# A change to a kernel

A Trainium2 kernel in raw Bass. Each change is traced through the code before it is run; then its result is given, and at the end why.

## The inputs

From the reference program:

~~~python
kernel_name = 'mk_gnn_resnorm_d4_gnn_r16_3f6014'
~~~

The reference program's inputs, by name, type and shape:

~~~text
x: float32 [1875, 256]
src: int32 [60000]
dst: int32 [60000]
edge_type_2: int32 [60000]
edge_type_8: int32 [60000]
L0_gnn_conv_weights: float32 [8, 4, 256, 64]
L0_gnn_attn_l: float32 [8, 4, 64]
L0_gnn_attn_r: float32 [8, 4, 64]
L0_gnn_h_bias: float32 [256]
L1_gnn_W_rel: float32 [2, 256, 256]
L1_gnn_b_rel: float32 [2, 256]
L1_gnn_W_ih: float32 [1024, 256]
L1_gnn_b_ih: float32 [1024]
L1_gnn_b_hh: float32 [1024]
L1_gnn_W1: float32 [128, 256]
L1_gnn_b1: float32 [128]
L1_gnn_W2: float32 [128, 128]
L1_gnn_b2: float32 [128]
L1_gnn_W3: float32 [256, 128]
L1_gnn_b3: float32 [256]
L2_gnn_W_proj1: float32 [256, 256]
L2_gnn_b_proj1: float32 [256]
L2_gnn_W_l1: float32 [256, 256]
L2_gnn_b_l1: float32 [256]
L2_gnn_W_r1: float32 [256, 256]
L2_gnn_W_proj2: float32 [256, 256]
L2_gnn_b_proj2: float32 [256]
L2_gnn_W_l2: float32 [256, 256]
L2_gnn_b_l2: float32 [256]
L2_gnn_W_r2: float32 [256, 256]
L3_gnn_weight: float32 [256, 256]
L3_gnn_attn_l: float32 [4, 64]
L3_gnn_attn_r: float32 [4, 64]
~~~

## The kernel

This version passes the check below. Parts that the changes do not touch are left out, as marked.

~~~python
import concourse.bass as bass
from concourse import mybir
from contextlib import ExitStack
F32 = mybir.dt.float32
F16 = mybir.dt.float16
BF16 = mybir.dt.bfloat16
I32 = mybir.dt.int32
SP, DVE, PE = mybir.EngineType.SP, mybir.EngineType.DVE, mybir.EngineType.PE
U16 = mybir.dt.uint16
ALU = mybir.AluOpType
ACT = mybir.ActivationFunctionType
AX = mybir.AxisListType
N = 1875
E = 60000
D = 256
P = 128
NT = -(-N // P)
NP = NT * P
NLAST = N - (NT - 1) * P
H = 4
HD = D // H
R8 = 8
R2 = 2
GR = 4
EP = GR * P * P
TILES = -(-E // P)
WIN = 16
WINS = -(-N // WIN)
NW = WINS * WIN
STEPS = E // P + WINS
SH = NT
KW = WIN * SH
# ... lines 33 to 35 left out
Q = 4 * P
FW = D + H
PG = 4
NG = P // PG
OPG = PG // 2 + 1
AU = 32
AS = 8
A_N = (STEPS - AS) // AU
TABS_AT = 10
NFS = 8
SC = -(-STEPS // P)
SFULL = SC - 1
GTAIL = -(-(STEPS - SFULL * P) // PG)
KOW = PG * SC * P
assert SFULL * P <= 512 and PG * P <= 512 and PG * SC * 3 * H <= 512
GB = 7
# ... lines 52 to 54 left out
GA = 4
NPL, NPB = 2 * NSLOT, 2 * NGB
def part_tiles(m):
    lo = GB * (m // 2) + GA * (m % 2)
    return lo, lo + (GB - GA if m % 2 else GA)
def part_landed(m):
    lo, hi = part_tiles(m)
    return 16 * (hi - lo) * (m // NPL + 1)
GC_UP, GC_DOWN = 5, 4
GC_ER, GC_ET = GC_UP * (NG - 1) // GC_DOWN, SC
LINE = 4
# ... lines 66 to 69 left out
assert STEPS % 2 == 0 and AU % 2 == 0 and KW * WINS < OPACK
# ... lines 71 to 79 left out
CW = NW // 4
CN = 3 * P
NC = NP // CN
STRIDE = -(-STEPS // LINE) * LINE
A_SLO, A_KEY, A_DJ, A_IDX, A_WS, A_WI, A_IOT = (STRIDE * i for i in range(7))
A_SEL = 7 * STRIDE
# ... lines 86 to 90 left out
A_XT0 = A_W0 + 2 * R8 * D
# ... lines 92 to 95 left out
A_OHT = A_KO + 2048
A_ERW = A_OHT + 2048
A_ERS = A_ERW + WINS * 3 * H // 2
A_OH = A_OHT
A_SK = A_OH + AS * (P // 2 + KW)
A_EV = A_ERS
# ... lines 102 to 105 left out
A_FA = A_ERS
A_CIN, A_CRF, A_CRB = A_SLO, A_WS, A_WS + Q
A_FL = A_DJ
A_NF, A_NL, A_NB = A_SEL + GB * FW, A_F, A_ERS + P * SC * H
# ... lines 110 to 117 left out
assert A_SK + 2 * AU <= A_ERS and GB * FW <= GR * STEPS
# ... lines 119 to 124 left out
A_WT = A_CH + 2 * NW
A_REM = A_WT + 12 * D
A_BI = A_REM + D
A_END = A_BI + 4 * D
# ... lines 129 to 132 left out
assert A_CNT + NW <= A_CH and A_B1 + R2 * NT * MW <= A_WT and A_B1 + 12 * CN <= A_CNT
SPAN = (2048 + 1 - (P - 1)) // P - 1
assert A_FS + NFS * 2 * FW <= A_END and A_BA + H * Q <= A_FA and A_FA + H * Q <= A_NB and A_NB + Q <= A_END and A_NF + Q <= A_NL and A_CRB + Q <= A_X + (NT - 1) * D and A_CH + 14 * D <= A_WT and A_CIN + 2 * Q <= A_FL and A_FL + 2 * Q <= A_WS and A_ERS + P * SC * H <= A_END and A_KO + 3 * KOW // 2 <= A_ERW
def build(nc, rec, x, xT, edge0, w0, a0l, a0r, cols, hrow, wrel, brow, wih, w1, w2, w3, b3, wp1, bp1, wl1, bl1, wr1, wp2, bp2, wl2, bl2, wr2,
          wt3, a3l, a3r, out):
    ctx = ExitStack()
    with ctx:
        sb = lambda n, s, d: ctx.enter_context(nc.sbuf_tensor(n, s, d))
        sem = lambda n: ctx.enter_context(nc.semaphore(n))
        feat_t = nc.dram_tensor("feat_table", (NP * R8, FW), F32).ap()
        rows_t = nc.dram_tensor("edge_rows", (P, TILES * FW), F32).ap()
        er_t = nc.dram_tensor("er_table", (NP * R8, H), F32).ap()
        xt_t = nc.dram_tensor("xt_table", (NP, D + 2 * H), F32).ap()
        sorted_t = nc.dram_tensor("sorted_records", (EP, 4), I32).ap()
        al_t = nc.dram_tensor("al_table", (NP, H), F32).ap()
        AR = sb("arena", [P, A_END], F32)
        ADJ = sb("adjacency", [P, R2, NW * SH], U16)
# ... lines 150 to 156 left out
        pcol = sb("pcol", [P, GR], F32)
        w16col = sb("w16col", [P, 1], F32)
        cnt = sb("cnt", [P, 4], F32)
        GI = sb("gather_idx", [P, 2, GB], I32)
        TCOL = sb("step_tile", [P, SC], F32)
# ... lines 162 to 166 left out
        E3 = sb("edge_ends", [P, 2, NT], I32)
        S3 = sb("scores3", [P, 3, NT * H], F32)
        SC16 = sb("edge_cols", [P, 2, H * GR], F32)
        SCOL = sb("step_times_128", [P, SC], F32)
        NXT = sb("next_tile", [P, GR, 4], I32)
        FLG = sb("unsorted_flag", [P, 1], I32)
        FLF = sb("unsorted_count", [P, 3], F32)
        RD = sb("lane_ends", [P, 2, GR * H], F32)
        BANKS = ctx.enter_context(nc.psum_tensor("bank", [P, 8 * 512], F32))
        PS = [BANKS[:, 512 * i:512 * (i + 1)] for i in range(8)]
        def ar(off, *dims, dt=None):
# ... lines 178 to 180 left out
            v = AR[:, off:off + n]
# ... lines 182 to 186 left out
        EARLY = ADJ[:, :, :].rearrange("p r k -> p (r k)").bitcast(F32)
        RL = EARLY[:, 0:4 * Q].bitcast(I32)
        RLv = RL.rearrange("p (n f) -> p n f", f=4)
        LI = EARLY[:, 4 * Q:5 * Q].bitcast(I32)
        LJ = EARLY[:, 5 * Q:6 * Q].bitcast(I32)
        IDm = EARLY[:, 7 * Q:8 * Q]
        AT = EARLY[:, 8 * Q:8 * Q + 4 * Q * 2].rearrange("p (a n) -> p a n", a=2)
        TMP = EARLY[:, 16 * Q:20 * Q]
        VL = EARLY[:, 20 * Q:20 * Q + 128].rearrange("p (k n) -> p k n", k=2)
        ELS = EARLY[:, 21 * Q:21 * Q + NT * 64].rearrange("p (t n) -> p t n", n=64)
        SB0 = 24 * Q
        DT = EARLY[:, SB0:SB0 + Q]
        DLO, DHI = EARLY[:, SB0 + Q:SB0 + 2 * Q], EARLY[:, SB0 + 2 * Q:SB0 + 3 * Q]
        RT = EARLY[:, SB0 + 3 * Q:SB0 + 7 * Q].bitcast(I32)
        LD = EARLY[:, SB0 + 7 * Q:SB0 + 8 * Q]
        OL, OLT, DGc, TRI, TRIT, JNK = (EARLY[:, SB0 + 8 * Q + P * j:SB0 + 8 * Q + P * (j + 1)] for j in range(6))
        JNK4 = EARLY[:, SB0 + 11 * Q:SB0 + 12 * Q]
        HI16 = EARLY[:, SB0 + 10 * Q:SB0 + 10 * Q + 16]
        CUR = EARLY[:, SB0 + 10 * Q + 16:SB0 + 10 * Q + 32]
        TOT = EARLY[:, SB0 + 10 * Q + 32:SB0 + 10 * Q + 48]
        RNK = EARLY[:, SB0 + 10 * Q + 48:SB0 + 10 * Q + 52]
        POS = EARLY[:, SB0 + 10 * Q + 52:SB0 + 10 * Q + 53].bitcast(I32)
        RS4 = EARLY[:, SB0 + 10 * Q + 56:SB0 + 10 * Q + 60].bitcast(I32)
        NTL = GR * P
        CMR = EARLY[:, SB0:SB0 + Q].bitcast(F16)[:, 0:RSTEPS]
        WSR = EARLY[:, SB0 + Q:SB0 + Q + RSTEPS]
        IDR = EARLY[:, SB0 + 2 * Q:SB0 + 2 * Q + RSTEPS]
        IDI = EARLY[:, SB0 + 3 * Q:SB0 + 3 * Q + RSTEPS].bitcast(I32)
        SELR = EARLY[:, 53 * Q:53 * Q + GR * RSTEPS // 2].bitcast(F16).rearrange("p (g s) -> p g s", g=GR)
        SEL16 = EARLY[:, 50 * Q:50 * Q + GR * STEPS // 2].bitcast(F16).rearrange("p (g s) -> p g s", g=GR)
        FL16 = EARLY[:, SB0 + 4 * Q:SB0 + 4 * Q + 3 * Q // 2].bitcast(F16).rearrange("p (f n) -> p f n", f=3)
        SLO, KEY, DJ, IDX, WS, IOT = (ar(o, STEPS) for o in (A_SLO, A_KEY, A_DJ, A_IDX, A_WS, A_IOT))
        OFF = ar(A_WI, STEPS // 2).bitcast(I32)
        WSI = ar(A_WS, STEPS).bitcast(I32)
        WSI2 = WSI.rearrange("p (n k) -> p n k", k=2)
        SEL = ar(A_SEL, GR, STEPS)
        Fl = ar(A_F, 4, Q)
        DST = Fl[:, 2, :].rearrange("p (g e) -> p g e", g=GR)
        SUM = ar(A_SUM, Q, H)
        AL = ar(A_AL, Q, H)
        DJR = ar(A_DJR, RSTEPS)
        RTAB = ar(A_TB, RSTEPS).bitcast(I32)
        HB = ar(A_HB, D)
        OHR = ar(A_OR, ORING, RG * P)
# ... lines 231 to 239 stand in the diff
        W0 = ar(A_W0, 2, R8 * D)
        XT0 = ar(A_XT0, 2, NP)
        FS = ar(A_FS, NFS, 2 * FW).rearrange("p k (r d) -> p k r d", d=FW)
        IE = ar(A_IE, Q).bitcast(I32)
# ... lines 244 to 251 stand in the diff
        FL = ar(A_FL, 2, Q)
        NF, NL, NB, CRF, CRB = (ar(o, Q)[0:H, :] for o in (A_NF, A_NL, A_NB, A_CRF, A_CRB))
        CIF, CIB = (ar(A_CIN + Q * j, Q)[0:H, :] for j in range(2))
        UNR = EARLY[0:H, 43 * Q:44 * Q]
        FB, FBf = ar(A_FB, RRING, FW), ar(A_FB, RRING * FW)
        SK = ar(A_SK, 2, AU)
        SLO_KEY = ar(A_SLO, 2, STRIDE)
        X, XT = ar(A_X, NT, D), ar(A_XT, 2, NP)
        B1, B2 = ar(A_B1, NT, D), ar(A_B2, NT, D)
        MT = [AR[:, A_B1 + MW * i:A_B1 + MW * (i + 1)] for i in range(R2 * NT)]
        CNTS = ar(A_CNT, NW)
        def parts(i):
            return [MT[i].bitcast(BF16)[:, D * q:D * (q + 1)] for q in range(3)]
        WIDE = [AR[:, A_B1 + D * i:A_B1 + D * (i + 1)] for i in range(R2 * NT)]
        def chunk(at, k, wide):
            if wide:
                return AR[:, at[1] + k * NW:at[1] + (k + 1) * NW]
            return AR[:, at[0] + k * NW // 2:at[0] + (k + 1) * NW // 2].bitcast(F16)
        REM = ar(A_REM, D)
        CH1, CH2 = (A_XT + 2 * NP - NW, A_B1 + R2 * NT * D), (A_CH, A_CH)
        CNTX = ar(A_XT, NW)
# ... lines 273 to 277 left out
        CH = ar(A_CH, 2, NW)
# ... lines 279 to 283 left out
        WT3 = ar(A_WT, 2, D + 2 * H)
        A3 = ar(A_WT + 528, 2, D)
        TMP3 = ar(A_WT + 1040, D)
        BROW = [ar(A_BI, 4 * D), ar(A_CH + 10 * D, 4 * D)]
        BPF = [AR[:, A_BI + 2 * D * j:A_BI + 2 * D * (j + 1)].bitcast(BF16) for j in range(2)]
        BP, BP2 = (f.rearrange("p (b n) -> p b n", n=D) for f in BPF)
        BSPLIT = [[AR[:, o + 2 * D * j:o + 2 * D * (j + 1)].bitcast(BF16) for j in range(3)] + [AR[:, o + 6 * D:o + (10 - k) * D]]
                  for k, o in ((1, A_WT + 1024), (0, A_CH))]
        GT = ar(A_B1, 6, CN)
        CC, HN, X1, X2 = ar(A_B1 + 6 * CN, 2, CN), ar(A_B1 + 8 * CN, 2, CN), ar(A_B1 + 10 * CN, CN), ar(A_B1 + 11 * CN, CN)
        names = """bias_ready turn_cols kb_mm ld_rec ld_w0 ld_xt ld_at ld_e3 consts fields idx_mm idx_ev vl_done tab_mm tab_ev tab_st feat_mm
            feat_ev diag_done bc_mm sel_free collected cmp_done ws_mm selr_ready djr_mm sel_ready fld_mm fld_ev steps_done a_oh a_mm a_ev a_add
            pool_link lane_mm lane_ev flags_in flags_mm tail_ready tail_mm cin_ready cin_mm exp_ready exp_done
            alpha_ready als_mm als_ev r_oh r_wgt r_mm ld_hb ld_x ld_bc ld_wt1 ht_ready ht_add
# ... lines 298 to 304 stand in the diff
        g_done = [sem(f"scores_gathered{i}") for i in range(NPL)]
        row_dma = [sem(f"row_buffer_moved{i}") for i in range(NRB)]
        fs_all = [16 * len(range(k, 4 * NT, NFS)) for k in range(NFS)]
        g3 = [sem(f"rows_gathered{i}") for i in range(len(GROUPS))]
        parts_all = [fs_all[k] + (16 * ((NPB + NPL - 1 - k) // NPL) if k < NPL else 0) for k in range(NRB)]
        REL = S3.rearrange("p a b -> p (a b)")[0:1, 0:RBLK - NRB].bitcast(I32)
        def offsets(engine, step, n, most, table=OFF):
            return nc.values_load_multi_w_load_instructions(
                table[0:1, bass.ds(step, n)],
                engines=[engine], min_val=0, max_val=most,
                skip_runtime_bounds_check_because="window and tile numbers of the walk stay in range for any sorted edges")[1]
        def kc_total(n):
            return PG // 2 * n + min(n, GTAIL)
        def xt_bank(n, q):
# ... lines 319 to 321 left out
        def _(sp):
# ... lines 323 to 327 left out
            sp.dma_start(AT[:, 0, :], a0l.broadcast_to([P, R8 * D])).then_inc(s["ld_at"], 16)
            sp.dma_start(AT[:, 1, :], a0r.broadcast_to([P, R8 * D])).then_inc(s["ld_at"], 16)
# ... lines 330 to 332 left out
            sp.wait_ge(s["flag_ready"], 1)
# ... lines 334 to 337 left out
            ftr = feat_t.rearrange("(t p r) d -> t p r d", p=P, r=R8)
            def store_scores():
                sp.wait_ge(s["tab_ev"], 2)
                sp.dma_start(er_t.rearrange("(t p r) h -> p t (r h)", p=P, r=R8), ELS[:, :, 32:64]).then_inc(s["er_st"], 16)
# ... lines 342 to 349 left out
            for m in range(NPB):
                k = m % NPL
                lo, hi = part_tiles(m)
                sp.wait_ge(g_done[k], part_landed(m))
                sp.dma_start(rows_b[:, lo:hi, :], PLACE[k]).then_inc(row_dma[k], 16)
# ... lines 355 to 413 left out
        def _(pool):
# ... lines 415 to 429 left out
            g.iota(pcol[:, :], pattern=[[P, GR]], base=0, channel_multiplier=1, allow_small_or_imprecise_dtypes=True)
            g.iota(w16col[:, :], pattern=[[0, 1]], base=0, channel_multiplier=WIN, allow_small_or_imprecise_dtypes=True)\
             .then_inc(s["consts"], 1)
            pool.wait_ge(s["flag_ready"], 1)
            unsorted = pool.value_load(FLG[0:1, 0:1], min_val=0, max_val=EP)
            with pool.If(unsorted >= 1):
                g.memset(TRI, 1.0).then_inc(s["srt_t"], 1)
                g.memset(TRIT, 1.0).then_inc(s["srt_t"], 1)
                pool.wait_ge(s["srt_t"], 2)
                g.affine_select(out=TRI, in_=TRI, compare_op=ALU.is_gt, fill=0.0, base=0,
                                pattern=[[-1, P]], channel_multiplier=1)
                g.affine_select(out=TRIT, in_=TRIT, compare_op=ALU.is_gt, fill=0.0, base=0,
                                pattern=[[1, P]], channel_multiplier=-1).then_inc(s["srt_tv"], 1)
                with pool.Fori(0, NTL) as i:
                    pool.wait_ge(s["srt_e"], i + 1)
                    pool.sem_inc(s["pool_gate"], 1)
                    g.indirect_dma_start(out=sorted_t, out_offset=bass.IndirectOffsetOnAxis(ap=POS, axis=0),
                                         in_=RS4, in_offset=None).then_inc(s["srt_put"], 16)
                pool.wait_ge(s["srt_put"], 16 * NTL)
# ... lines 449 to 455 stand in the diff
                pool.wait_ge(row_dma[k], fs_all[k])
            pool.wait_ge(s["sel_free"], 1)
            for m in range(NPB):
                k = m % NPL
                if m >= NPL:
                    pool.wait_ge(row_dma[k], fs_all[k] + 16 * (m // NPL))
                    pool.wait_ge(s["collected"], m - NPL + 1)
                lo, hi = part_tiles(m)
                for t in range(lo, hi):
                    g.indirect_dma_start(out=PLACE[k][:, t - lo, :], out_offset=None, in_=feat_t,
                                         in_offset=bass.IndirectOffsetOnAxis(ap=IE[:, t:t + 1], axis=0))\
                     .then_inc(g_done[k], 16)
            pool.wait_ge(s["ld_e3"], 16)
            pool.wait_ge(s["t_st"], 32 * len(GROUPS))
            for t in range(NT):
                g.indirect_dma_start(out=AG3[:, t, :], out_offset=None, in_=al_t,
                                     in_offset=bass.IndirectOffsetOnAxis(ap=E3[:, 0, t:t + 1], axis=0)).then_inc(g3[t // 4], 16)
                g.indirect_dma_start(out=G3[:, t, :], out_offset=None, in_=xt_t,
                                     in_offset=bass.IndirectOffsetOnAxis(ap=E3[:, 1, t:t + 1], axis=0)).then_inc(g3[t // 4], 16)
        @block.scalar
        def _(act):
# ... lines 477 to 479 left out
                a.activation(FS[:, k, :, D:FW], ELS[:, i // 4, 8 * c:8 * c + 8].rearrange("p (r h) -> p r h", h=H), ACT.Copy).then_inc(s["tab_st"], 1)
            for i in range(NT * 4):
                if i == NFS:
                    act.wait_ge(s["tab_ev"], 2)
                    for j in range(NFS):
                        row_scores(j)
                act.wait_ge(s["feat_mm"], i + 1)
                if i >= NFS:
                    act.wait_ge(row_dma[i % NFS], 16 * (i // NFS))
                a.activation(FS[:, i % NFS, :, 0:D], PS[i % 4][:, :].rearrange("p (r d) -> p r d", d=D), ACT.Copy).then_inc(s["feat_ev"], 1)
                if i >= NFS:
                    row_scores(i)
            def collect(m):
                lo, hi = part_tiles(m)
# ... lines 494 to 500 stand in the diff
            for k in range(NFS):
                act.wait_ge(row_dma[k], fs_all[k])
            act.wait_ge(s["feat_mm"], NT * 4)
            act.wait_ge(s["er_st"], 16)
            act.wait_ge(s["erw_ready"], 1)
            for g in range(NG):
                if g >= 3:
                    act.wait_ge(s["er_mm"], g - 2)
                for j in range(PG // 2, PG):
                    act.wait_ge(s["kb_mm"], PG * g + j + 1)
                    a.activation(KO[g % 3][:, 512 * j:512 * j + SFULL * P], PS[j][:, 0:SFULL * P], ACT.Copy).then_inc(s["kc_ev"], 1)
                if g < GTAIL:
                    a.activation(KO[g % 3][:, PG * 512:PG * 512 + PG * P], PS[6 + g % 2][:, 0:PG * P], ACT.Copy)\
                     .then_inc(s["kc_ev"], 1)
# ... lines 515 to 517 left out
            act.wait_ge(s["er_mm"], NG)
            for c in range(SC):
                act.wait_ge(s["et_mm"], c + 1)
                if c >= 2:
                    act.wait_ge(s["sc_mm"], c - 1)
                n = min(P, STEPS - P * c)
                a.activation(ET[0:n, c % 2, :], PS[4 + c % 2][0:n, :], ACT.Copy).then_inc(s["et_ev"], 1)
                z = Z0 + (ZN - Z0) // SC * c
                cleared = zero(z, z + (ZN - Z0) // SC if c < SC - 1 else ZN)
# ... lines 527 to 566 left out
            act.wait_ge(s["flag_ready"], 2)
# ... lines 568 to 675 left out
        def _(dve):
            v = nc.vector
            chain = [0]
            def link(ins):
                chain[0] += 1
                ins.then_inc(s["dve_link"], 1)
                dve.wait_ge(s["dve_link"], chain[0])
            LDv = LD.rearrange("p (g e) -> p g e", g=GR)
            LIf = EARLY[:, 7 * Q:8 * Q].rearrange("p (g e) -> p g e", g=GR)
            def sort_records():
# ... lines 686 to 693 left out
                DTi = JNK4.bitcast(I32)
# ... lines 695 to 701 left out
                with dve.Fori(0, NTL) as i:
                    v.tensor_scalar(OL, iota128[:, :], DLO[:, bass.ds(i, 1)], None, ALU.is_equal)
                    v.tensor_scalar(HI16, iota16[:, :], DHI[:, bass.ds(i, 1)], None, ALU.is_equal).then_inc(s["srt_oh"], 1)
# ... lines 705 to 712 left out
                slink(v.tensor_tensor(JNK[:, 16:32], JNK[:, 16:32], TOT, ALU.subtract))
# ... lines 714 to 718 left out
                with dve.Fori(0, NTL) as i:
                    col = bass.ds(i, 1)
                    v.tensor_scalar(OL, iota128[:, :], DLO[:, col], None, ALU.is_equal)
                    v.tensor_scalar(HI16, iota16[:, :], DHI[:, col], None, ALU.is_equal)
# ... lines 723 to 725 left out
                    v.tensor_scalar(JNK, PS[1][:, 0:P], DT[:, col], None, ALU.is_equal).then_inc(s["srt_link"], 1)
# ... lines 727 to 735 left out
                    v.tensor_copy(RS4, RT[:, bass.ds(i * 4, 4)])
# ... lines 737 to 746 left out
            v.tensor_reduce(FLF[:, 0:1], LIf.rearrange("p g e -> p (g e)"), AX.X, ALU.add).then_inc(s["flag_cmp"], 1)
            dve.wait_ge(s["flag_mm"], 1)
            v.tensor_copy(FLG[:, 0:1], PS[0][:, 0:1]).then_inc(s["flag_ready"], 1)
            dve.wait_ge(s["flag_ready"], 1)
# ... lines 751 to 756 left out
            v.scalar_tensor_tensor(Fl[:, 1, :], RLv[:, :, 2], float(KW), LJ, ALU.mult, ALU.add)
            v.tensor_copy(Fl[:, 2, :], RLv[:, :, 1])
            link(v.scalar_tensor_tensor(IDm, RLv[:, :, 1], float(R8), RLv[:, :, 3], ALU.mult, ALU.add))
            dve.wait_ge(s["consts"], 1)
            for g in range(GR):
                v.tensor_scalar(LKEY[:, g, P:P + 1], pcol[:, g:g + 1], float(P), None, ALU.mult)
# ... lines 763 to 766 left out
            v.scalar_tensor_tensor(Fl[:, 3, :], RLv[:, :, 0], float(R8), RLv[:, :, 3], ALU.mult, ALU.add)\
# ... lines 768 to 781 left out
                last = v.tensor_scalar(DG[:, P * g:P * (g + 1)], ident[:, :], DST[:, g, P - 1:P], None, ALU.mult)
            last.then_inc(s["diag_done"], 1)
            dve.wait_ge(s["tab_mm"], 1)
            v.tensor_copy(ELS[:, 0:8, :].rearrange("p t n -> p (t n)"), PS[6][:, :]).then_inc(s["tab_ev"], 1)
            v.tensor_copy(ELS[:, 8:NT, :].rearrange("p t n -> p (t n)"), PS[7][:, 0:(NT - 8) * 64]).then_inc(s["tab_ev"], 1)
            dve.wait_ge(s["bc_mm"], 1)
            link(v.tensor_scalar(TMP[:, 0:Q], PS[4][:, :], w16col[:, 0:1], 0.0, ALU.is_lt, ALU.add, accum_out=cnt[:, 0:1]))
            link(v.tensor_scalar(TMP[:, 0:Q], PS[4][:, :], LKEY[:, 0, P:P + 1], 0.0, ALU.is_lt, ALU.add, accum_out=cnt[:, 2:3]))
            v.tensor_tensor(cnt[:, 1:2], cnt[:, 0:1], pcol[:, 0:1], ALU.add)
            link(v.tensor_tensor(cnt[:, 3:4], cnt[:, 2:3], pcol[:, 0:1], ALU.add))
            v.tensor_scalar(CMR, IOT[:, 0:RSTEPS], cnt[:, 3:4], None, ALU.is_ge)
            CMP = TMP[:, 0:STEPS // 2 + 1].bitcast(F16)[:, 0:STEPS]
            v.tensor_scalar(CMP, IOT, cnt[:, 1:2], None, ALU.is_ge).then_inc(s["cmp_done"], 1)
            dve.wait_ge(s["ws_mm"], 1)
# ... lines 796 to 805 stand in the diff
            for g in range(GR):
                v.tensor_scalar(SEL16[:, g, :], TMP[:, 1024:1024 + STEPS], pcol[:, g:g + 1], None, ALU.is_equal)
            v.tensor_copy(FL16.rearrange("p f n -> p (f n)"), Fl[:, 0:3, :].rearrange("p f n -> p (f n)")).then_inc(s["sel_ready"], 1)
            dve.wait_ge(s["fld_mm"], 1)
            v.tensor_copy(SLO[:, 0:512], PS[4][:, :])
            v.tensor_copy(SLO[:, 512:STEPS], PS[5][:, 0:STEPS - 512]).then_inc(s["fld_ev"], 1)
            dve.wait_ge(s["fld_mm"], 2)
            v.scalar_tensor_tensor(DJ[:, 0:512], WS[:, 0:512], -float(WIN), PS[6][:, :], ALU.mult, ALU.add)
            v.scalar_tensor_tensor(DJ[:, 512:STEPS], WS[:, 512:STEPS], -float(WIN), PS[7][:, 0:STEPS - 512], ALU.mult, ALU.add)\
             .then_inc(s["fld_ev"], 1)
            dve.wait_ge(s["fld_ev"], 2)
            link(v.tensor_scalar(TMP[:, 0:STEPS], DJ, 0.0, 1e6, ALU.is_lt, ALU.mult))
            link(v.tensor_scalar(TMP[:, 1024:1024 + STEPS], DJ, float(WIN - 1), 1e6, ALU.is_gt, ALU.mult))
            link(v.tensor_tensor(KEY, TMP[:, 0:STEPS], TMP[:, 1024:1024 + STEPS], ALU.add))
            link(v.scalar_tensor_tensor(KEY, DJ, float(SH), KEY, ALU.mult, ALU.add))
            dve.wait_ge(s["fld_mm"], 3)
            v.tensor_tensor(KEY[:, 0:512], KEY[:, 0:512], PS[4][:, :], ALU.add)
            v.tensor_tensor(KEY[:, 512:STEPS], KEY[:, 512:STEPS], PS[5][:, 0:STEPS - 512], ALU.add)
            link(v.tensor_tensor(IDR, IOT[:, 0:RSTEPS], WSR, ALU.subtract))
            v.tensor_copy(IDI, IDR)
            for g in range(GR):
                last = v.tensor_scalar(SELR[:, g, :], IDR, pcol[:, g:g + 1], None, ALU.is_equal)
            last.then_inc(s["selr_ready"], 1)
            dve.wait_ge(s["selr_ready"], 1)
# ... lines 830 to 835 stand in the diff
                n = min(P, STEPS - P * c)
                dve.wait_ge(s["key_mm"], c + 1)
                v.tensor_scalar(TCOL[0:n, c:c + 1], PS[6 + c % 2][0:n, P:P + 1], 1.0 / P, None, ALU.mult)
                if n < P:
                    v.memset(KEY16[:, c, :], -1.0)
                    link(v.memset(TMP[:, 0:1], 0.0))
                v.tensor_scalar(KEY16[0:n, c, :], PS[6 + c % 2][0:n, 0:P], SCOL[0:n, c:c + 1], None, ALU.subtract)\
                 .then_inc(s["key_ev"], 1)
# ... lines 844 to 849 stand in the diff
            v.memset(sameb[:, :, P - 1], 0.0)
            link(v.tensor_tensor(sameb[:, :, 0:P - 1], DST[:, :, 0:P - 1], DST[:, :, 1:P], ALU.is_equal))
            v.tensor_scalar(FL.rearrange("p f n -> p (f n)"), FL.rearrange("p f n -> p (f n)"), -1.0, BIG, ALU.add, ALU.mult)
            for j, e in enumerate((0, P - 1)):
                for h in range(H):
                    last = v.tensor_copy(RD[:, j, :].rearrange("p (g h) -> p g h", h=H)[:, :, h], DST[:, :, e])
            last.then_inc(s["flags_in"], 1)
            dve.wait_ge(s["flags_mm"], 1)
            D0R, D1R = PS[4][0:H, :], PS[5][0:H, :]
            link(v.tensor_copy(UNR, D0R))
            link(v.tensor_copy(REL, D0R[0:1, RB:RB * (RBLK - NRB + 1):RB]))
            link(v.tensor_single_scalar(REL, REL, 7, ALU.arith_shift_right))
            v.tensor_tensor(REL, REL, iota480[0:1, RB:RB * (RBLK - NRB + 1):RB], ALU.add)
            v.memset(FLF[:, 2:3], 0.0)
            link(v.tensor_tensor(NF[:, 0:TILES - SPAN], UNR[:, 0:TILES - SPAN], D1R[:, SPAN:TILES], ALU.is_equal))
            link(v.tensor_reduce(FLF[0:H, 2:3], NF[:, 0:TILES - SPAN], AX.X, ALU.max))
            v.memset(NL[:, 0:1], 0.0)
            link(v.tensor_tensor(NL[:, 1:Q], UNR[:, 1:Q], D1R[:, 0:Q - 1], ALU.is_equal))
            link(v.tensor_tensor(UNR, UNR, D1R, ALU.is_equal))
            link(v.tensor_tensor(NF, UNR, NL, ALU.mult))
            v.tensor_scalar(NF, NF, -1.0, BIG, ALU.add, ALU.mult).then_inc(s["flag_cmp"], 1)
            def rest_of_links(k):
                if k == 0:
                    v.memset(NB[:, Q - 1:Q], 0.0)
                    link(v.tensor_tensor(NB[:, 0:Q - 1], UNR[:, 0:Q - 1], NL[:, 1:Q], ALU.mult))
# ... lines 875 to 891 stand in the diff
                    v.tensor_scalar(KO[g % 3][:, 512 * j:512 * j + SFULL * P], PS[j][:, 0:SFULL * P], pcol[:, 0:1], None, ALU.is_equal)\
                     .then_inc(s["oht"], 1)
                dve.wait_ge(s["kc_ev"], kc_total(g + 1))
                half = KO[g % 3][:, PG // 2 * 512:KOW if g < GTAIL else PG * SFULL * P]
                v.tensor_scalar(half, half, pcol[:, 0:1], None, ALU.is_equal).then_inc(s["oht"], 1)
            def sum_parts(g):
                dve.wait_ge(s["er_mm"], g + 1)
                n = PG * SC
                v.tensor_reduce(ERSf[:, n * H * g:n * H * (g + 1)],
                                PS[4 + g % 2][:, 0:n * 3 * H].rearrange("p (s q h) -> p s h q", q=3, h=H), AX.X, ALU.add)\
                 .then_inc(s["er_red"], 1)
            for g in range(NG):
                compare(g)
                if g:
# ... lines 906 to 909 left out
            for c in range(SC):
                n = min(P, STEPS - P * c)
                if c >= 2:
                    dve.wait_ge(s["sc_mm"], c - 1)
                v.tensor_scalar(SELT[0:n, c % 2, :], IOT[0:n, 0:Q], TCOL[0:n, c:c + 1], None, ALU.is_equal).then_inc(s["selt"], 1)
            link(v.tensor_scalar(WSI, WS, float(KW), None, ALU.mult))
            link(v.tensor_single_scalar(OFF, WSI2[:, :, 1], 15, ALU.logical_shift_left))
            link(v.tensor_tensor(OFF, OFF, WSI2[:, :, 0], ALU.bitwise_or))
            def pair_offsets(step, n):
                low = KW * (WINS - 1)
                pairs = offsets(DVE, step, n // 2, low * (OPACK + 1))
                at = []
                for pair in pairs:
                    for half in (pair & (OPACK - 1), pair >> 15):
                        at.append(nc.s_assert_within(half, 0, low, skip_runtime_bounds_check_because="a window's number times its width"))
                return at
            def onehots(st, lo, key):
                v.tensor_scalar(OHS[st % AS], iota128[:, :], lo, None, ALU.is_equal)
                v.tensor_scalar(OHK[st % AS], iota480[:, :], key, None, ALU.is_equal).then_inc(s["a_oh"], 1)
            def add_step(i, st, off):
                dve.wait_ge(s["a_ev"], i * AU + (st + 1))
                dve.wait_ge(s["a_add"], i * AU + (st + 1))
                dst = ADJ[:, :, bass.ds(off, KW)]
# ... lines 933 to 938 left out
            with dve.Fori(0, A_N) as i:
                offs = pair_offsets(i * (AU // 2), AU)
                dve.wait_ge(s["a_oh"], i * AU + AS)
                v.tensor_copy(SK, SLO_KEY[:, :, bass.ds(i * AU + AS, AU)]).then_inc(s["turn_cols"], 1)
                dve.wait_ge(s["turn_cols"], i + 1)
                for u in range(AU):
                    add_step(i, u, offs[u])
                    onehots(AS + u, SK[:, 0, u:u + 1], SK[:, 1, u:u + 1])
            offs = pair_offsets(A_N * AU // 2, STEPS - A_N * AU)
            for st in range(A_N * AU, STEPS):
                add_step(0, st, offs[st - A_N * AU])
# ... lines 950 to 957 left out
            def scan(dst, src, back, ops, heads, lo, hi):
                rev = (lambda ap: ap[:, ::-1]) if back else (lambda ap: ap)
                for h in heads:
                    ins = v.tensor_tensor_scan(rev(dst[:, h, P * lo:P * hi]), rev(FL[:, back, P * lo:P * hi]),
                                               rev(src[:, h, P * lo:P * hi]), -BIG if ops[0] == ALU.add else 0.0, *ops)
# ... lines 963 to 980 left out
            for lo, hi in ((0, G_EARLY), (G_EARLY, GR)):
                dve.wait_ge(s["lane_ev"], hi)
                part = S[:, :, P * lo:P * hi]
                link(v.scalar_tensor_tensor(part, part, 0.2, part, ALU.mult, ALU.max))
                forward = scan(FA, S, 0, (ALU.add, ALU.max), range(H), lo, hi)
                if hi == GR:
                    forward.then_inc(s["tail_ready"], 1)
                backward = scan(BA, S, 1, (ALU.add, ALU.max), range(H), lo, hi)
            backward.then_inc(s["tail_ready"], 1)
            segment_totals(0, ALU.add, ALU.max, -BIG)
            for h in range(H):
                v.tensor_tensor(S[:, h, :], S[:, h, :], BA[:, h, :], ALU.subtract).then_inc(s["exp_ready"], 1)
# ... lines 993 to 1010 left out
            def places(i):
# ... lines 1012 to 1014 left out
                v.tensor_tensor(OHR[:, i % ORING, 0:n * P].rearrange("p (s j) -> p s j", j=P),
                                iota128[:, :].rearrange("p (a j) -> p a j", a=1).to_broadcast([P, n, P]),
                                DJR[:, RG * i:RG * i + n].rearrange("p (s a) -> p s a", a=1).to_broadcast([P, n, P]),
                                ALU.is_equal).then_inc(s["r_oh"], 1)
# ... lines 1019 to 1027 left out
            def bias_parts(n, k):
                row = lambda ap: ap[0:3, 0:n * D]
                part = lambda q: ident[0:3, q:q + 1]
                hi, mid, lo, rem = BSPLIT[k]
                link(v.tensor_copy(row(hi), row(BROW[k])))
                link(v.tensor_tensor(row(rem), row(BROW[k]), row(hi), ALU.subtract))
                link(v.tensor_copy(row(mid), row(rem)))
                link(v.tensor_tensor(row(lo), row(rem), row(mid), ALU.subtract))
                link(v.tensor_scalar(row(BPF[k]), row(hi), part(0), None, ALU.mult))
                link(v.scalar_tensor_tensor(row(BPF[k]), row(mid), part(1), row(BPF[k]), ALU.mult, ALU.add))
                v.scalar_tensor_tensor(row(BPF[k]), row(lo), part(2), row(BPF[k]), ALU.mult, ALU.add).then_inc(s["bias_ready"], 1)
# ... lines 1039 to 1048 left out
            def normalise(n, t0, t1):
                dve.wait_ge(s["std_ready"], n)
                link(v.reciprocal(RS[:, t0:t1], RS[:, t0:t1]))
                for t in range(t0, t1):
                    ins = v.tensor_scalar(X[:, t, :], X[:, t, :], MV[:, t, 0:1], RS[:, t:t + 1], ALU.subtract, ALU.mult)
# ... lines 1054 to 1063 left out
            dve.wait_ge(s["flag_ready"], 2)
# ... lines 1065 to 1082 left out
            def rest(n, slot, bank, done, before):
                hi, mid, lo = parts(slot)
# ... lines 1085 to 1087 left out
                link(v.scalar_tensor_tensor(REM, PS[bank][:, 0:D], 0.0, hi, ALU.max, ALU.subtract))
                link(v.tensor_copy(mid, REM))
                v.tensor_tensor(lo, REM, mid, ALU.subtract).then_inc(done, 1)
# ... lines 1091 to 1094 left out
            with dve.If(large < 1):
                for n in range(R2 * NT):
                    rest(n, n, 4 + n % 3, s["m_ev"], n)
# ... lines 1098 to 1102 left out
            def agg_evac(dst, total):
# ... lines 1104 to 1106 left out
                v.memset(dst[:, :, NW:NP], 0.0).then_inc(s["agg_evd"], 1)
# ... lines 1108 to 1116 left out
            lastn = NW - (NT - 1) * P
# ... lines 1118 to 1161 left out
            for u in range(2):
                with dve.If(large < 1):
                    for t in range(NT):
                        rest(R2 * NT + u * NT + t, t, t % 4, s["p_ev"], u * NT + t)
# ... lines 1166 to 1207 left out
            for q, (t0, t1) in enumerate(GROUPS):
# ... lines 1209 to 1215 left out
                v.tensor_tensor(sc, sc, wide(m3, n), ALU.subtract).then_inc(s["s3_ready"], 1)
# ... lines 1217 to 1240 left out
                for t in range(t0, t1):
                    ins = v.tensor_scalar(X[:, t, :], X[:, t, :], MV[:, t, 0:1], RS[:, t:t + 1], ALU.subtract, ALU.mult)
                ins.then_inc(s["ln_done"], 1)
        @block.tensor
        def _(pe):
# ... lines 1246 to 1248 left out
            pe.wait_ge(s["flag_cmp"], 1)
            mm(PS[0][:, 0:1], ones[:, :], FLF[:, 0:1], start=True, stop=True).then_inc(s["flag_mm"], 1)
            pe.wait_ge(s["flag_ready"], 1)
# ... lines 1252 to 1293 left out
            def select(lhs, b0):
                for (bank, lo, hi) in ((b0, 0, 512), (b0 + 1, 512, STEPS)):
                    for g in range(GR):
                        ins = mm(PS[bank][:, 0:hi - lo], lhs(g), SEL16[:, g, lo:hi], start=(g == 0), stop=(g == GR - 1))
# ... lines 1298 to 1304 left out
            def step_keys(c):
                pe.wait_ge(s["fld_ev"], 2)
                if c >= 2:
                    pe.wait_ge(s["key_ev"], c - 1)
                n = min(P, STEPS - P * c)
                for g in range(GR):
                    ins = mm(PS[6 + c % 2][0:n, 0:P + 1], SEL[:, g, P * c:P * c + n], LKEY[:, g, :],
                             start=(g == 0), stop=(g == GR - 1))
                ins.then_inc(s["key_mm"], 1)
            def row_places():
                pe.wait_ge(s["selr_ready"], 1)
                pe.wait_ge(s["steps_done"], 1)
                for g in range(GR):
                    ins = mm(PS[4][:, 0:RSTEPS], FL16[:, 2, P * g:P * (g + 1)], SELR[:, g, :], start=(g == 0), stop=(g == GR - 1))
# ... lines 1319 to 1325 stand in the diff
            for i in range(4 * NT):
                if i in between:
                    between[i]()
                t, c = i // 4, i % 4
                if i >= 4:
                    pe.wait_ge(s["feat_ev"], i - 3)
                for k in range(2):
                    ins = mm(PS[c][:, :], XT0[:, k, P * t:P * (t + 1)], W0[:, k, 512 * c:512 * (c + 1)],
                             start=(k == 0), stop=(k == 1))
                ins.then_inc(s["feat_mm"], 1)
            pe.wait_ge(s["flags_in"], 1)
            for j in range(2):
                for g in range(GR):
                    ins = tr(PS[4 + j][0:H, P * g:P * (g + 1)], RD[:, j, H * g:H * (g + 1)], ident[:, :])
            ins.then_inc(s["flags_mm"], 1)
            pe.wait_ge(s["flag_cmp"], 2)
# ... lines 1342 to 1347 stand in the diff
                for j in range(PG):
                    if g and j < PG // 2:
                        pe.wait_ge(s["oht"], OPG * (g - 1) + j + 1)
                    elif g:
                        pe.wait_ge(s["kc_ev"], kc_total(g - 1) + j - PG // 2 + 1)
                    if j == 0 and g >= 2:
                        pe.wait_ge(s["kc_ev"], kc_total(g - 1))
                    p = PG * g + j
                    row = ident16[:, p:p + 1].to_broadcast([P, P])
                    ins = mm(PS[j][:, 0:SFULL * P], row, KEY16[:, 0:SFULL, :].rearrange("p c e -> p (c e)"), start=True, stop=True)
                    if g < GTAIL:
# ... lines 1359 to 1365 stand in the diff
                for j in range(PG):
                    for c in range(SC if g < GTAIL else SFULL):
# ... lines 1368 to 1374 stand in the diff
                if g + 1 < NG:
                    broadcast_keys(g + 1)
                er_group(g)
            pe.wait_ge(s["er_red"], NG)
            def step_transposes(c):
                n = min(P, STEPS - P * c)
                if c >= 2:
                    pe.wait_ge(s["et_ev"], c - 1)
                for h in range(H):
                    ins = tr(PS[4 + c % 2][0:n, P * h:P * (h + 1)], ERS[:, 0:n, c, h], ident[:, :])
                ins.then_inc(s["et_mm"], 1)
            step_transposes(0)
            for c in range(SC):
                if c + 1 < SC:
                    step_transposes(c + 1)
                n = min(P, STEPS - P * c)
                pe.wait_ge(s["et_ev"], c + 1)
                pe.wait_ge(s["selt"], c + 1)
                for g in range(GR):
                    ins = mm(PS[g][:, :], SELT[0:n, c % 2, P * g:P * (g + 1)], ET[0:n, c % 2, :], start=(c == 0), stop=False)
                ins.then_inc(s["sc_mm"], 1)
# ... lines 1396 to 1418 left out
            for n in range(2):
                for i, (src, e, bank) in enumerate(((FA, P - 1, 5), (BA, 0, 4))):
                    ends = src.rearrange("p h (g e) -> p h g e", g=GR)[:, :, :, e]
# ... lines 1422 to 1430 left out
            pe.wait_ge(s["flag_ready"], 2)
            large = pe.value_load(FLG[0:1, 0:1], min_val=0, max_val=P)
            def bias_rows(t):
                mm(BANKS[:, D * t:D * (t + 1)], ones[0:1, :], HB[0:1, :], start=(t % 2 == 0), stop=False, skip_group_check=True)
# ... lines 1435 to 1447 left out
            for st in range(RSTEPS):
                if st % RK == 0:
                    places = offsets(PE, st, min(RK, RSTEPS - st), (RRING - 1) * FW * PACK + (NT - 1) * D, RTAB)
# ... lines 1451 to 1455 left out
                mm(BANKS[:, bass.ds(out_at, D)], OHR[:, (st // RG) % ORING, P * (st % RG):P * (st % RG + 1)],
                   FBf[:, bass.ds(places[st % RK] >> 12, D)], start=False, stop=False, skip_group_check=True).then_inc(s["r_mm"], 1)
            def transpose_x(n, q, src, ready, before):
# ... lines 1459 to 1461 left out
                for k in range(2):
                    for j in range(min(4, NT - 4 * q)):
                        ins = tr(PS[xt_bank(n, q) + k][:, P * j:P * (j + 1)], src[:, 4 * q + j, P * k:P * (k + 1)], ident[:, :])
# ... lines 1465 to 1532 left out
            for t in range(NT):
                w = min(P, NW - P * t)
# ... lines 1535 to 1613 left out
def layout(i):
# ... lines 1615 to 1619 left out
    rec[:E, 0] = g["src"]
# ... lines 1621 to 1630 left out
    return [
        ("rec", rec), ("x", c(g["x"])), ("xT", xT), ("edge0", c(np.stack([g["src"][:NP], g["dst"][:NP]]).reshape(2, NT, P).transpose(2, 0, 1))),
        ("w0", c(g["L0_gnn_conv_weights"].transpose(2, 0, 1, 3).reshape(D, R8 * D))),
# ... lines 1634 to 1657 left out
~~~

## The check

Each version is built for the chip and then run in the instruction-level simulator with its race detector on. The run must end, and the outputs must be finite and agree with the reference within bounds. A version can fail by a data race, a semaphore race, a deadlock, NaN or inf, wrong values, a read of memory that it has not written, or a refusal by the build. The simulator fills memory that was never written with NaN and refuses most reads of bytes that still belong to an earlier tile. The race detector takes semaphore waits and drains, with what follows from them, as order. Queue order serves between TensorE's matmuls and transposes, except in the row-tile case below; on another engine it does not order a compute instruction's write after an earlier compute instruction's read, whatever the distance. It also counts as data races, when nothing orders them, two engines on one PSUM bank and 32-partition quadrant, reads included; two matmuls from different row tiles of one tiling mode into one bank and quadrant; and two Pool instructions in which different Q7 cores both read or both write the same 16 partitions, the cores being counted from each operand's start partition. A wait on an engine's compute instruction covers its earlier compute instructions. Most reads of SBUF or PSUM bytes last written under another tensor's name are refused, padding included.

## Change 1, to the kernel above

~~~diff
--- before.py
+++ after.py
@@ -231,9 +231,12 @@
         DG = EARLY[:, 43 * Q:44 * Q]
         LKEY = EARLY[:, 44 * Q:44 * Q + GR * (P + 1)].rearrange("p (g e) -> p g e", g=GR)
         KEY16 = EARLY[:, 47 * Q:47 * Q + SC * P // 2].bitcast(F16).rearrange("p (c e) -> p c e", e=P)
-        OFFP = EARLY[:, 45 * Q + 8:45 * Q + 8 + P * SC].bitcast(I32)
-        ERF = EARLY[:, 48 * Q:48 * Q + WINS * H].rearrange("p (w h) -> p w h", h=H)
-        ERG = EARLY[:, 49 * Q:49 * Q + WINS * H].rearrange("p (w h) -> p w h", h=H)
+        ERT = EARLY[0:WINS, 48 * Q:49 * Q]
+        ERH = EARLY[0:WINS, 49 * Q:50 * Q].rearrange("p (h c) -> p h c", h=H)
+        SELW = EARLY[:, 4 * Q:4 * Q + STEPS]
+        ERR = EARLY[:, 8 * Q:8 * Q + H * STRIDE].rearrange("p (h s) -> p h s", h=H)
+        ERS3 = EARLY[:, 36 * Q:36 * Q + 3 * H * STRIDE // 2].bitcast(BF16)
+        ERQ, ERK = ERS3.rearrange("p (q h s) -> p q h s", q=3, h=H), ERS3.rearrange("p (k s) -> p k s", k=3 * H)
         OHS = [AR[:, A_OH + k * (P // 2 + KW):A_OH + k * (P // 2 + KW) + P // 2].bitcast(F16) for k in range(AS)]
         OHK = [AR[:, A_OH + k * (P // 2 + KW) + P // 2:A_OH + (k + 1) * (P // 2 + KW)].bitcast(F16) for k in range(AS)]
         EV = [AR[:, A_EV + k * KW:A_EV + (k + 1) * KW].bitcast(U16).rearrange("p (r k) -> p r k", r=R2) for k in range(AS)]
@@ -244,8 +247,6 @@
         SLOT = [ar(o, GB, FW) for o in (A_RING, A_RING + GB * FW, A_SEL)]
         PLACE = [SLOT[k // 2][:, GA:GB, :] if k % 2 else SLOT[k // 2][:, 0:GA, :] for k in range(NPL)]
         KO = [AR[:, A_KO + k * KOW // 2:A_KO + (k + 1) * KOW // 2].bitcast(F16) for k in range(3)]
-        ERW = AR[:, A_ERW:A_ERS].bitcast(BF16)
-        ERWv = ERW.rearrange("p (w q h) -> p w q h", q=3, h=H)
         ERS, ERSf = AR[:, A_ERS:A_ERS + P * SC * H].rearrange("p (a c h) -> p a c h", c=SC, h=H), ar(A_ERS, P * SC * H)
         ET, SELT = ar(A_ET, 2, 4 * P), ar(A_SELT, 2, 4 * P)
         S, FA, BA = ar(A_S, H, Q), ar(A_FA, H, Q), ar(A_BA, H, Q)
@@ -298,7 +299,7 @@
             var_ready std_ready ln_done xt_mm xt_eva xt_evd h_mm h_ev m_mm m_ev chunk_ready chunk_used agg_eva
             agg_evd gate_mm gate_ev c_ready tc_ready hn_ready x1_mm x1_ev x2_mm x2_ev x3_mm x3_add ld_b2 ld_wt2 ld_wt3
             p_mm p_ev hi_ready cnt_red cnt_mm big_mm o_mm o_ready nrm_done h_ready pool_gate vl3_done t_mm t_ev t_st key_mm
-            key_ev er_st er_ld erw_ready kc_ev oht er_mm er_red et_mm et_ev selt sc_mm flag_cmp flag_mm
+            key_ev er_st er_ld ers_in ers_mm ers_ev erw_ready kc_ev oht er_mm er_red et_mm et_ev selt sc_mm flag_cmp flag_mm
             flag_ready srt_oh srt_hist srt_add srt_pre srt_a srt_b srt_c srt_d srt_e srt_put srt_link
             srt_in srt_t srt_tv ld_sorted s3_ready s3_exp out_st dve_link""".split()
         s = {n: sem(n) for n in names}
@@ -449,7 +450,7 @@
                 pool.dma_start(RL.rearrange("p (g n) -> p g n", g=GR),
                                sorted_t.rearrange("(g t e) f -> t g (e f)", g=GR, t=P)).then_inc(s["ld_sorted"], 16)
             pool.wait_ge(s["er_st"], 16)
-            pool.dma_start(ERF, er_t[0:NW * R8, :].rearrange("(w c) h -> c w h", c=P)).then_inc(s["er_ld"], 16)
+            pool.dma_start(ERT, er_t[0:NW * R8, :].rearrange("(w c) h -> w (c h)", c=P)).then_inc(s["er_ld"], 16)
             g.memset(SUM[:, TILES:Q, :], 0.0).then_inc(s["pool_link"], 1)
             pool.wait_ge(s["idx_ev"], 1)
             for k in range(NFS):
@@ -494,7 +495,7 @@
                 act.wait_ge(g_done[m % NPL], part_landed(m))
                 a.activation(SUM[:, lo:hi, :], PLACE[m % NPL][:, :, D:FW], ACT.Copy).then_inc(s["collected"], 1)
             ZN = NW * SH * R2 // 2
-            Z0 = 44 * Q
+            Z0 = 36 * Q
             ZW = Z0 // NG
             def zero(lo, hi):
                 return a.activation(EARLY[:, lo:hi], ones[:, 0:1].to_broadcast([P, hi - lo]), ACT.Copy, scale=0.0)
@@ -796,10 +797,7 @@
             v.tensor_scalar(WS[:, 0:512], PS[5][:, :], 1.0, None, ALU.subtract)
             v.tensor_scalar(WS[:, 512:STEPS], PS[6][:, 0:STEPS - 512], 1.0, None, ALU.subtract)
             link(v.tensor_scalar(WSR, PS[7][:, 0:RSTEPS], 1.0, None, ALU.subtract))
-            link(v.memset(OFFP, 0))
-            for c in range(SC):
-                n = min(P, STEPS - P * c)
-                v.tensor_scalar(OFFP.rearrange("p (a c) -> p a c", c=SC)[:, 0:n, c], WS[:, P * c:P * c + n], float(3 * H), None, ALU.mult)
+            v.tensor_scalar(SELW, WS, pcol[:, 0:1], None, ALU.is_equal)
             link(v.tensor_tensor(TMP[:, 1024:1024 + STEPS], IOT, WS, ALU.subtract))
             for g in range(GR):
                 v.tensor_scalar(SEL[:, g, :], TMP[:, 1024:1024 + STEPS], pcol[:, g:g + 1], None, ALU.is_equal)
@@ -830,6 +828,9 @@
             link(v.tensor_single_scalar(IDI, IDI, RRING - 1, ALU.bitwise_and))
             link(v.tensor_scalar(WSR, WSR, float(D), None, ALU.mult))
             v.scalar_tensor_tensor(RTAB, IDI, float(FW * PACK), WSR, ALU.mult, ALU.add).then_inc(s["steps_done"], 1)
+            v.memset(ERQ[:, :, :, STEPS:STRIDE], 0.0)
+            dve.wait_ge(s["er_ld"], 16)
+            v.tensor_copy(ERH, ERT.rearrange("p (c h) -> p h c", h=H)).then_inc(s["ers_in"], 1)
             for c in range(SC):
                 link(v.tensor_scalar(SCOL[:, c:c + 1], pcol[:, 0:1], float(P * c), float(P), ALU.add, ALU.mult))
             for c in range(SC):
@@ -844,6 +845,17 @@
             dve.wait_ge(s["key_mm"], SC)
             dve.wait_ge(s["djr_mm"], 1)
             v.scalar_tensor_tensor(DJR, WSR, -float(P) / D, PS[4][:, 0:RSTEPS], ALU.mult, ALU.add).then_inc(s["sel_free"], 1)
+            def split_step_scores(n, lo, hi, src):
+                dve.wait_ge(s["ers_mm"], n)
+                hi_, mid, low = (ERQ[:, q, :, lo:hi] for q in range(3))
+                rest = ERR[:, :, lo:hi]
+                link(v.tensor_copy(hi_, src))
+                v.tensor_tensor(rest, src, hi_, ALU.subtract).then_inc(s["ers_ev"], 1)
+                dve.wait_ge(s["ers_ev"], n)
+                link(v.tensor_copy(mid, rest))
+                return v.tensor_tensor(low, rest, mid, ALU.subtract)
+            split_step_scores(1, 0, 512, BANKS[:, 4 * 512:8 * 512].rearrange("p (h s) -> p h s", h=H))
+            split_step_scores(2, 512, STEPS, PS[7][:, 0:H * (STEPS - 512)].rearrange("p (h s) -> p h s", h=H)).then_inc(s["erw_ready"], 1)
             same, sameb = (FL[:, j, :].rearrange("p (g e) -> p g e", g=GR) for j in range(2))
             v.memset(same[:, :, 0], 0.0)
             v.tensor_tensor(same[:, :, 1:P], DST[:, :, 1:P], DST[:, :, 0:P - 1], ALU.is_equal)
@@ -875,17 +887,11 @@
                 else:
                     row = (NB, NL)[k - 1]
                     link(v.tensor_scalar(row, row, -1.0, BIG, ALU.add, ALU.mult))
-            dve.wait_ge(s["er_ld"], 16)
             for k in range(NFS):
                 dve.wait_ge(row_dma[k], fs_all[k])
             dve.wait_ge(s["feat_mm"], NT * 4)
             dve.wait_ge(s["big_mm"], 1)
             v.tensor_copy(FLG[:, 0:1], PS[6][:, 0:1]).then_inc(s["flag_ready"], 1)
-            link(v.tensor_copy(ERWv[:, :, 0, :], ERF))
-            link(v.tensor_tensor(ERG, ERF, ERWv[:, :, 0, :], ALU.subtract))
-            link(v.tensor_copy(ERWv[:, :, 1, :], ERG))
-            link(v.tensor_tensor(ERF, ERG, ERWv[:, :, 1, :], ALU.subtract))
-            v.tensor_copy(ERWv[:, :, 2, :], ERF).then_inc(s["erw_ready"], 1)
             def compare(g):
                 for j in range(PG // 2):
                     dve.wait_ge(s["kb_mm"], PG * g + j + 1)
@@ -1319,7 +1325,20 @@
                 ins.then_inc(s["djr_mm"], 1)
             between = {TABS_AT: score_tables, 16: last_destinations, 19: windows_begun, 22: lambda: step_field(0, 0),
                        24: lambda: step_field(1, 2), 27: lambda: step_field(2, 1)}
+            def step_scores(n):
+                if n == 0:
+                    pe.wait_ge(s["ers_in"], 1)
+                    pe.wait_ge(s["sel_free"], 1)
+                    pe.wait_ge(s["key_ev"], SC)
+                    for h in range(H):
+                        ins = mm(PS[4 + h][:, 0:512], ERH[:, h, :], SELW[0:WINS, 0:512], start=True, stop=True)
+                else:
+                    pe.wait_ge(s["ers_ev"], 1)
+                    for h in range(H):
+                        ins = mm(PS[7][:, (STEPS - 512) * h:(STEPS - 512) * (h + 1)], ERH[:, h, :], SELW[0:WINS, 512:STEPS], start=True, stop=True)
+                ins.then_inc(s["ers_mm"], 1)
             between[42] = row_places
+            between.update({46: lambda: step_scores(0), 51: lambda: step_scores(1)})
             between.update({30 + 2 * c: (lambda c=c: step_keys(c)) for c in range(SC)})
             pe.wait_ge(s["ld_xt"], 16)
             pe.wait_ge(s["ld_w0"], 16)
@@ -1342,6 +1361,7 @@
             mm(PS[6][:, 0:1], ones[:, :], FLF[:, 2:3], start=True, stop=True).then_inc(s["big_mm"], 1)
             pe.wait_ge(s["steps_done"], 1)
             pe.wait_ge(s["erw_ready"], 1)
+            pe.wait_ge(s["flag_ready"], 2)
             pe.wait_ge(s["key_ev"], SC)
             pe.wait_ge(s["feat_ev"], NT * 4)
             def broadcast_keys(g):
@@ -1359,7 +1379,6 @@
                         ins = mm(PS[6 + g % 2][:, P * j:P * (j + 1)], row, KEY16[:, SFULL, :], start=True, stop=True)
                     ins.then_inc(s["kb_mm"], 1)
             def er_group(g):
-                offs = offsets(PE, PG * SC * g, PG * SC, 3 * H * (WINS - 1), OFFP)
                 pe.wait_ge(s["oht"], OPG * (g + 1))
                 if g >= 2:
                     pe.wait_ge(s["er_red"], g - 1)
@@ -1368,7 +1387,7 @@
                         k = SC * j + c
                         lo = 512 * j + P * c if c < SFULL else 512 * PG + P * j
                         ins = mm(PS[4 + g % 2][:, 3 * H * k:3 * H * (k + 1)], KO[g % 3][:, lo:lo + P],
-                                 ERW[:, bass.ds(offs[k], 3 * H)], start=True, stop=True)
+                                 ERK[:, :, P * c + PG * g + j], start=True, stop=True)
                 ins.then_inc(s["er_mm"], 1)
             broadcast_keys(0)
             for g in range(NG):
~~~

### Trace

1. Hunks in order.
 a. Views: `OFFP`, `ERF`, `ERG` go. New are `ERT` (48Q), `ERH` (49Q), `SELW` (4Q), `ERR` (8Q) and `ERS3`/`ERQ`/`ERK` (36Q, bf16).
 b. `ERW`, `ERWv` go.
 c. Semaphores `ers_in`, `ers_mm`, `ers_ev` are added.
 d. The Pool DMA of `er_t` lands as window × (c h).
 e. ACT `Z0` goes from 44Q to 36Q.
 f. DVE: the offset table is replaced by `SELW`.
 g. DVE: a pad memset, an earlier `er_ld` wait, and the copy to `ERH`.
 h. DVE: `split_step_scores` twice, giving `erw_ready`.
 i. DVE: the old split is removed after `flag_ready`.
 j. PE: `step_scores` at 46 and 51, banks 4 to 7.
 k. PE: an added wait `flag_ready` 2.
 l. PE: `er_group` reads `ERK` at a static index.

2. Constants. WINS = 118, NW = 1888, STEPS = 468+118 = 586, SC = 5, SFULL = 4, STRIDE = 588, NG = 32, GTAIL = ceil(74/4) = 19. EARLY holds 2·1888·15/2 = 28320 words, about 55.3Q. `ERS3` takes 12·588/2 = 3528 words, from 18432 to 21960; DG and UNR begin at 43Q = 22016, so it fits. `ERR` takes 2352 words, 8Q to 12.6Q, inside AT. `SELW` takes 4Q to 5Q+74, over LI and LJ. `ERT` fills 48Q to 49Q and KEY16 ends at 47Q+320. `ERH` ends at 50Q, where SEL16 starts.

3. Is the DMA shape right? `er_t[0:NW * R8, :]` is 15104 rows = 118·128, and `"(w c) h -> w (c h)"` is [118, 512], equal to `ERT`. Rows are node·8+relation by `"(t p r) h -> p t (r h)"`, so c is the place in the window. All 118 partitions are written, and they are the only ones read: `ERH` has the same 118.

4. Does the new matmul give the old operand? `mm(PS[4 + h][:, 0:512], ERH[:, h, :], SELW[0:WINS, 0:512])` contracts over w: out[c, s] = sum over w of er[w, c, h]·(WS[s] == w). The stationary operand is [118,128], the moving one [118,512], and the output fills one bank. `pcol[:, 0:1]` is the partition number, and `WS` is written ahead of the `link` on WSR, which covers it. The value is the window's score per step, which the old dynamic offset selected. A padded node's value enters a sum with weight 0; the old code multiplied the same rows by zero one-hot entries in the last window's steps, so a NaN there would already have surfaced.

5. Index in `er_group`. `ERK[:, :, P * c + PG * g + j]` gives 12 columns at stride 588, ordered (q h), matching `"p (s q h) -> p s h q"`. KO column block (j, c) holds KEY16 row p = 4g+j, which is step 128c+p. First trip: g=0, j=0, c=0 gives step 0. Middle: g=18, j=3, c=4 gives 512+75 = 587, below 588, and `v.memset(ERQ[:, :, :, STEPS:STRIDE], 0.0)` wrote 586 and 587. Last: g=31 has c up to 3, step 384+127 = 511. Every read byte is written.

6. The split. Trip 1: wait `ers_mm` 1; hi from banks 4 to 7 as [P,4,512]; `link`; rest = src − hi, incrementing `ers_ev` to 1; wait 1; mid; `link`; low. Trip 2 uses PS[7] columns 0 to 295, waits `ers_mm` 2, and `ers_ev` reaches 2. Each dependent read has a wait before it, which the Trainium skill on the Vector engine requires even on one engine. Only one PSUM input occurs in the subtract. Its SBUF input and PSUM input both start at partition 0. The final increment covers trip 1's unmarked `low`.

7. PSUM order. `step_scores(0)` overwrites banks 4 to 7. Previous readers: DJR from bank 4 (`sel_free`), KEY adds from 4 and 5 (earlier on DVE), keys from 6 and 7 (`key_ev` 5). `step_scores(1)` rewrites bank 7 after `ers_ev` 1, which follows both reads of trip 1. The flag transposes in 4 and 5 wait `flags_in`, later on DVE than trip 2. `big_mm` in 6 waits `flag_cmp` 2. ACT works on banks 0 to 3 in this phase. The Trainium skill on PSUM makes any two engines on one bank and quadrant a collision; none remains here. Starts clearing other columns' bits in bank 7 harm nothing, since each output is a single matmul.

8. Does moving `erw_ready` earlier open a hole? Previously it followed the FLG copy from PS[6], which `broadcast_keys` overwrites at g=0. Now `pe.wait_ge(s["flag_ready"], 2)` stands there, and DVE gives the second increment after all flag work. ACT also waits `erw_ready`, which now arrives early; its first KO write still waits `kb_mm`, issued by PE only after that new wait. So KO over arena bytes stays behind DVE's flag work. That closes it.

9. Zeroing. In the loop over groups ACT clears below `Z0`; 18432/32 = 576 exactly, covering `SELW` and `ERR`, last used before `erw_ready`. The range from 36Q holds `ERQ` and is cleared after `act.wait_ge(s["er_mm"], NG)`, when the last ERK read is complete. (28320−18432)//5 = 1977, and the last piece runs to ZN, so everything is cleared. The group-loop zero call is in left-out lines and is taken to use `ZW`.

10. Earlier owners. LJ is read by `v.scalar_tensor_tensor(Fl[:, 1, :], ...)`, many links before SELW. AT feeds the score vectors, ahead of `tab_mm`; its readers are left out, but DVE writes `ERR` well after waiting on `tab_mm`. No printed view lies between 36Q and 43Q.

11. Deadlock? DVE now waits `er_ld` before the key evacuations, and `step_keys(2)` at PE index 34 needs `key_ev` 1. So er_ld must arrive with rows 0 to 33 issued. The chain is Pool after `er_st`, SP after `tab_ev` 2, DVE after the tables at index 10: nothing in it needs PE past 34, provided SP calls `store_scores` before its row loop needs rows past 33. The call is in left-out lines 342 to 349. ACT's first row scores themselves wait `tab_ev` 2, so SP cannot store a complete first row earlier than that. This remains the open risk.

12. Remaining waits. PE at 46 waits `sel_free`, which needs `djr_mm` from 42 and `key_mm` 5 from 38: both earlier. Keys 30 to 38, 42, 46, 51 do not clash. `flag_ready` 2 needs `feat_mm` 60 and `big_mm`, issued before the PE wait, plus row stores that PE does not hold. No cycle is printed.

13. Weighing. Values, indices and PSUM reuse close on printed lines. The riskiest new access is the overwrite of banks 4 to 7 at index 46, closed by `pe.wait_ge(s["sel_free"], 1)` and `pe.wait_ge(s["key_ev"], SC)`. The residual doubt is the unseen place of `store_scores`, which would give a hang. The forecast is a pass.

Verdict before the run: it passes the check (chance of passing: 80 in 100).

### Result

The version passed the check. It also gave the right result on a Trainium2 chip.

## Why change 1 passed

A near version failed with a data race:

~~~text
PsumBankConflict: PSUM bank conflict (core 0): DVE READ(bank) and the earlier PE WRITE(bank) both use PSUM bank 6, partitions 0-31, and nothing orders them: the earlier instruction is PE instruction #232 and engine DVE is only synchronized with PE instructions through #224.
Prior Instruction I-9971 :  PE Matmult out=[dt.float32@bank_set+3456:[[4096, 128], [1, 128]]] in=[dt.float16@adjacency_set+48640:[[56640, 128], [1, 128]], dt.float16@ident16_set+3:[[128, 128], [0, 128]]] start_tensor_calc=True stop_tensor_calc=True tile_size=(128, 128) tile_position=(0, 0)  update:S[kb_mm]++1
[cut]
~~~

From that version to this one:

~~~diff
--- before.py
+++ after.py
@@ -1362,4 +1362,5 @@
             pe.wait_ge(s["steps_done"], 1)
             pe.wait_ge(s["erw_ready"], 1)
+            pe.wait_ge(s["flag_ready"], 2)
             pe.wait_ge(s["key_ev"], SC)
             pe.wait_ge(s["feat_ev"], NT * 4)
~~~

The passing kernel had no explicit wait for the copy `v.tensor_copy(FLG[:, 0:1], PS[6][:, 0:1])` before `broadcast_keys(0)`. It was protected because `erw_ready` was incremented later on DVE, by `v.tensor_copy(ERWv[:, :, 2, :], ERF)`, and a wait on an engine's compute instruction covers its earlier compute instructions. The change moves `erw_ready` to the second `split_step_scores`, ahead of the flag work, so that cover is lost. The added `pe.wait_ge(s["flag_ready"], 2)` restores it: the copy itself makes that second increment.

The near version lacks only this line. Its message names a DVE read and a PE write of bank 6. The output offset 3456 is 6·512 + 384, and the identity column is 3, so the matmul is group 0, j = 3, into `PS[6 + g % 2][:, P * j:P * (j + 1)]`. The DVE read is likely the FLG copy; the message does not quote it. That copy reads column 0 and the matmul writes columns 384 to 511, but the stated check counts bank and quadrant. The Trainium skill's PSUM page makes the same rule a hardware error on trn2, disjoint columns included. The near version on a chip: not run.

The new matmuls' own reuse of banks 4 to 7 is held by `sel_free`, `key_ev` and `ers_ev`.

The trace in hindsight. The forecast was right. Step 8 decided it: it saw `erw_ready` move ahead of the FLG copy and named the new `flag_ready` wait, which the near version's failure confirms as necessary. One clause of it, in step 8, is false, though the verdict does not rest on it.

Step 13 ranked the overwrite of banks 4 to 7 as riskiest, while the near run points at step 8's wait. Step 8's "after all flag work" is false: `rest_of_links` is defined just before the FLG copy, and the printed lines between them hold no call of it, so its `NB` and `NL` writes can only come after the second increment. Only the flag work's PSUM reads are all behind that increment, and of those the FLG copy from bank 6 is what the wait has to cover; PE's `flag_cmp` 2 wait already covers the reads of banks 4 and 5. Step 9 took the group-loop zero call as using `ZW`, and step 10 left AT's readers unseen. Step 11 left the place of `store_scores` open; the run ended, so no hang arises there in the simulator, and the chip gave the right result too.

To carry over. When a semaphore's increment moves earlier on its engine, list every earlier instruction that its waiters were relying on it to cover, PSUM reads by bank and quadrant included, and find the wait that covers each one now.
